# A change to a kernel

A Trainium2 kernel in raw Bass. Each change is traced through the code before it is run; then its result is given, and at the end why.

## The inputs

From the reference program:

~~~python
kernel_name = 'mk_hybrid_d1_jaxref_r8_c2da5f'
~~~

The reference program's inputs, by name, type and shape:

~~~text
L0_attn_a_x: float32 [16, 512, 128]
L0_attn_a_ln0_w: float32 [128]
L0_attn_a_ln0_b: float32 [128]
L0_attn_a_ln1_w: float32 [4, 128]
L0_attn_a_ln1_b: float32 [4, 128]
L0_attn_a_ln2_w: float32 [4, 128]
L0_attn_a_ln2_b: float32 [4, 128]
L0_attn_a_time_decay: float32 [4, 128]
L0_attn_a_time_first: float32 [4, 128]
L0_attn_a_tmk: float32 [4, 128]
L0_attn_a_tmv: float32 [4, 128]
L0_attn_a_tmr: float32 [4, 128]
L0_attn_a_Wk: float32 [4, 128, 128]
L0_attn_a_Wv: float32 [4, 128, 128]
L0_attn_a_Wr: float32 [4, 128, 128]
L0_attn_a_Wo: float32 [4, 128, 128]
L0_attn_a_cmk: float32 [4, 128]
L0_attn_a_cmr: float32 [4, 128]
L0_attn_a_Wck: float32 [4, 512, 128]
L0_attn_a_Wcv: float32 [4, 128, 512]
L0_attn_a_Wcr: float32 [4, 128, 128]
L0_attn_b_w_qkv: float32 [192, 128]
L0_attn_b_w_out: float32 [128, 64]
L0_attn_b_b_out: float32 [128]
L0_ffn_w_gate: float32 [352, 128]
L0_ffn_w_up: float32 [352, 128]
L0_ffn_w_down: float32 [128, 352]
~~~

## The kernel

This version passes the check below. Parts that the changes do not touch are left out, as marked.

~~~python
from contextlib import ExitStack
import concourse.bass as bass
from concourse import mybir
F32 = mybir.dt.float32
U32 = mybir.dt.uint32
I32 = mybir.dt.int32
ALU = mybir.AluOpType
ACT = mybir.ActivationFunctionType
AX = mybir.AxisListType.X
L, NB, T, C, F, I, D = 4, 16, 512, 128, 512, 352, 64
NT = T // 128
NR = L * NB
EPS = 1e-5
JUST_OVER_1 = 1.0 + 2.0 ** -22
SIXTH_UP, LEAST_UP = JUST_OVER_1 / 6.0, JUST_OVER_1 * 1e-12
MAGIC = 1.5 * 2.0 ** 22
STEP, FLOOR = 2.0 ** 22, 1.25 * 2.0 ** 22
# ... lines 18 to 24 stand in the diff
KC = [(0, 128), (128, 128), (256, 96)]
Q_AT = 58
FFN_AT = NR + 5
LN2_LAG = 6
EARLY = 10
ATT_AT, FFN2_AT = FFN_AT + 16, FFN_AT + 25
TICKS = FFN2_AT + 35
class Waits:
    def __init__(self, engine):
        self.engine, self.seen = engine, {}
    def wait_ge(self, semaphore, value):
        if value > self.seen.get(semaphore, 0):
            self.seen[semaphore] = value
            self.engine.wait_ge(semaphore, value)
class Steps:
    def __init__(self, semaphore):
        self.semaphore, self.n = semaphore, 0
    def next(self):
        self.n += 1
        return self.semaphore, 1
    def so_far(self):
        return self.semaphore, self.n
class Bank:
    def __init__(self, ap):
        self.ap, self.until = ap, (None, 0)
    def hand_over(self, semaphore, value):
        before, self.until = self.until, (semaphore, value)
        return before
def hybrid_program(nc, x_in, weights, vecs, rows, fp4w, qkv, wout, mask, ident, out):
    ctx = ExitStack()
    with ctx:
        def sb(name, shape, dt=F32):
            return ctx.enter_context(nc.sbuf_tensor(name, shape, dt))
        def ring(name, n, shape):
            return [sb(f"{name}{k}", shape) for k in range(n)]
# ... lines 60 to 81 stand in the diff
        WU = sb("WU", [128, I])
        WD = sb("WD", [128, 3, 128])
        wqkv = sb("wqkv", [64, 3, 128])
        AW = sb("AW", [128, 2, 128])
        wo_s = sb("wo_s", [64, 128])
        msk = sb("msk", [128, 128])
        idn = sb("idn", [128, 128])
        mhalf = sb("mhalf", [128, 2 * NT])
        ps = ctx.enter_context(nc.psum_tensor("ps", [128, 8, 512], F32))
        bank = [Bank(ps[:, k, :]) for k in range(8)]
# ... lines 92 to 99 stand in the diff
        dh1, dh2 = ring("dh1", 2, [128, T]), ring("dh2", 2, [128, T])
        xt, xk, xc, cr = [ring(k, 2, [128, T]) for k in ("xt", "xk", "xc", "cr")]
        kf = ring("kf", 3, [128, 4, T])
        big = sb("big", [128, 4, T])
        Wl = [W[:, l, :] for l in range(L)]
        hh = [Wl[k][:, 0:NT * I] for k in range(3)]
        qw, qm, qt = Wl[0][:, 0:NQ], Wl[1][:, 0:NQ], Wl[2][:, 0:NQ]
        hq = [[Wl[3][:, k * T:(k + 1) * T] for k in range(3)], [ed[0][:, 0, :], ed[0][:, 1, :], ed[1][:, 0, :]]]
# ... lines 108 to 116 stand in the diff
        iz = xi
        xsc = ring("xsc", 2, [128, 2, 32])
# ... lines 119 to 143 stand in the diff
        q_steps, q_y, q_xq, q_turned, wg_done, wu_done, wd_done = [sem(k) for k in (
            "q_steps", "q_y", "q_xq", "q_turned", "wg", "wu", "wd")]
        aw_mm, aw_done = sem("aw_mm"), sem("aw")
        f_res, fx_am, fx_s, fx_ri, fx_y, fx_m, fx_t, fx_q, fx_xq, f_turned, fx_done = [sem(k) for k in (
            "f_res", "fx_am", "fx_s", "fx_ri", "fx_y", "fx_m", "fx_t", "fx_q", "fx_xq", "f_turned", "fx")]
        g_mm, u_mm, silu_done, hu_done, fh_am, fh_s, fh_ri = [sem(k) for k in (
# ... lines 150 to 155 left out
        sim_mm, msk_done, amax_done, ap_done, ari_done, p_turned, pt_done, pv_mm, a_x = [sem(k) for k in (
            "sim_mm", "msk", "amax", "ap", "ari", "p_turned", "pt", "pv_mm", "a_x")]
        chunk = lambda a, j: a[:, j * 128:(j + 1) * 128]
        by_tok = lambda a: a[:, :].rearrange("p (j c) -> p j c", j=NT)
        to_toks = lambda k: row[:, k:k + 1, :].to_broadcast([128, NT, 128])
# ... lines 161 to 180 stand in the diff
                    last = e.bn_stats(g.of(g.st, n)[:, 2 * k:2 * k + 2, :].rearrange("p a s -> p (a s)"),
                                      src[:, k * 256:(k + 1) * 256].rearrange("p (a c) -> p c a", a=2))
# ... lines 183 to 205 stand in the diff
                return e.tensor_reduce(am, values, AX, ALU.max, apply_absolute_value=True)
            def block_scale(s, am):
                return e.tensor_scalar(s, am, SIXTH_UP, LEAST_UP, ALU.mult, ALU.max)
# ... lines 209 to 217 left out
            def weights_rounded(u):
                if u == 0:
# ... lines 220 to 228 left out
                    e.tensor_tensor(qt, qt, qm, ALU.subtract).then_inc(q_steps, 1)
            def init_stats(b):
                if 0 <= b < NB:
                    w.wait_ge(x_here[b if b < 4 else 3 + b // 4], 16 if b < 4 else 64)
                    stats(n_in, b, X[b])
            def init_affine(b):
# ... lines 235 to 262 stand in the diff
                    e.tensor_tensor_scan(pp[r % 2][:, 1:T + 1], col(wneg, r).to_broadcast([128, T]), pK[:, :], -1e38,
                                         ALU.add, ALU.max).then_inc(pp_done, 1)
            def sub_d(r):
                if 0 <= r < NR:
                    w.wait_ge(args_done, r - 1)
# ... lines 268 to 278 stand in the diff
                    w.wait_ge(v_mm, r + 1)
                    w.wait_ge(p_done, r - 1)
                    e.tensor_tensor(rv[r % 2][:, :], er[r % 2][:, :], pV[:, :], ALU.mult).then_inc(rv_done, 1)
# ... lines 282 to 307 left out
            def gated(r):
                if 0 <= r < NR:
# ... lines 310 to 312 left out
                    e.scalar_tensor_tensor(out=p[r % 2][:, :], in0=pV[:, :], scalar=1.0, in1=rv[r % 2][:, :],
                                           op0=ALU.add, op1=ALU.mult).then_inc(p_done, 1)
            def rwkv(r):
                if 0 <= r < NR:
# ... lines 317 to 326 stand in the diff
                    stats(n_2, r, X[r % NB])
            def mix_k(r):
                if 0 <= r < NR:
                    w.wait_ge(kf_mm[3], r - 1)
                    w.wait_ge(dh2_done, r + 1)
# ... lines 332 to 427 left out
            def a_add(n):
                if n in range(NB):
# ... lines 430 to 432 left out
                    for j in range(NT):
                        last = e.scalar_tensor_tensor(
                            out=chunk(X[n], j), in0=chunk(pKV, j), scalar=sm[n % 2][:, 0, j:j + 1], in1=chunk(X[n], j),
                            op0=ALU.mult, op1=ALU.add)
                    last.then_inc(a_x, 1)
            prepare_vectors()
            for t in range(TICKS):
                fh_sub(ffn_job(t - 7), 1)
# ... lines 441 to 447 stand in the diff
                bn1(t - 2)
# ... lines 449 to 456 left out
                gated(t - 6)
# ... lines 458 to 473 stand in the diff
                fx_scale(ffn_job(t - 2))
                mul_up(ffn_job(t - 5), 3)
# ... lines 476 to 487 stand in the diff
                mul_s1(t - 5)
                fh_inverse(ffn_job(t - 5))
                a_mask(att_job(t - 5), 0)
        def gpsimd():
            e = nc.gpsimd
            w, own = Waits(e), Steps(sem("gpsimd_steps"))
# ... lines 494 to 498 left out
            def roots(rs, st, done, scale=1.0, eps=EPS):
                k = st.shape[1]
                w.wait_ge(consts, PADS)
                e.tensor_scalar(rs[:, 2, :], st[:, :, 2], scale / 128.0, eps, ALU.mult, ALU.add).then_inc(*own.next())
                e.tensor_scalar(rs[:, 1, :], st[:, :, 1], -1.0, None, ALU.mult)
                w.wait_ge(*own.so_far())
                e.tensor_tensor(rs[:, 0, :], rs[:, 2, :], mhalf[:, 0:k], ALU.pow).then_inc(*own.next())
                w.wait_ge(*own.so_far())
                e.tensor_tensor(rs[:, 1, :], rs[:, 1, :], rs[:, 0, :], ALU.mult).then_inc(done, 1)
# ... lines 508 to 514 left out
            def weights_divided(u):
                if u == 0:
                    w.wait_ge(q_steps, 3)
                    e.tensor_tensor(blocks(qw), blocks(qw), spread(wsc[:, 0, :], NQ // 16), ALU.mult).then_inc(q_y, 1)
            def weights_scaled(u):
# ... lines 520 to 539 stand in the diff
                    w.wait_ge(bb_done, r + 1)
                    e.tensor_tensor(er[r % 2][:, :], er[r % 2][:, :], bb[r % 2][:, 0:T], ALU.add).then_inc(den_done, 1)
# ... lines 542 to 601 left out
            for t in range(TICKS):
# ... lines 603 to 614 left out
                fh_scaled(ffn_job(t - 9), 1)
# ... lines 616 to 622 stand in the diff
                weights_scaled(t - Q_AT - 5)
        def scalar():
            e = nc.scalar
            w = Waits(e)
            def normalise(g, n, src, dst):
                rs = g.of(g.rs, n)
                w.wait_ge(g.nr, n + g.lag + 1)
                for j in range(NT):
                    last = e.activation(chunk(dst, j), chunk(src, j), ACT.Identity, bias=rs[:, 1, j:j + 1],
                                        scale=rs[:, 0, j:j + 1])
                last.then_inc(g.z, 1)
# ... lines 634 to 636 left out
            def weights_kept():
                for n, (dst, scale, done) in enumerate(((WG, 1.0, wg_done), (WU, 1.0, wu_done))):
                    w.wait_ge(q_turned, n + 1)
                    e.activation(dst[:, :], pT[:, 0:I], ACT.Copy, scale=scale).then_inc(done, 1)
                w.wait_ge(q_turned, 3)
                for n, (o, k) in enumerate(KC):
# ... lines 643 to 672 stand in the diff
                    w.wait_ge(*lent_V[r])
                    w.wait_ge(r_mm, r + 1)
# ... lines 675 to 681 stand in the diff
                    e.activation(ed[r % 2][:, 0, :], dd[r % 2][:, :], ACT.Relu, bias=col(ew, r))
                    e.activation(ed[r % 2][:, 1, :], dd[r % 2][:, :], ACT.Relu, bias=col(wneg, r), scale=-1.0).then_inc(args_done, 1)
            def exp_d(r):
                if 0 <= r < NR:
                    w.wait_ge(*lent_T[r])
                    w.wait_ge(args_done, r + 1)
                    e.activation(pT[:, :], ed[r % 2][:, 0, :], ACT.Exp, scale=-1.0).then_inc(ed_done, 1)
            def exp_k(r):
                if 0 <= r < NR:
                    w.wait_ge(args_done, r + 1)
                    e.activation(ed[r % 2][:, 1, :], ed[r % 2][:, 1, :], ACT.Exp, scale=-1.0).then_inc(ek_done, 1)
# ... lines 693 to 699 stand in the diff
                    w.wait_ge(den_done, r + 1)
                    e.activation(rc[r % 2][:, :], er[r % 2][:, :].bitcast(I32), ACT.Exp, bias=SEED,
                                 scale=-LN2 / 2.0 ** 23).then_inc(seed_done, 1)
            def square_1(r):
                if 0 <= r < NR:
# ... lines 705 to 714 stand in the diff
                    w.wait_ge(xc_done, r - 1)
                    w.wait_ge(turned2, r + 1)
                    e.activation(h2[r % 2][:, 1:T + 1], pT[:, :], ACT.Identity, bias=v_of(r, LN2B),
                                 scale=v_of(r, LN2W)).then_inc(h2_done, 1)
# ... lines 719 to 729 left out
            def tanh_c(r):
                if 0 <= r < NR:
                    w.wait_ge(x_done, r - 1)
                    w.wait_ge(cr_mm, r + 1)
                    e.activation(cr[r % 2][:, :], pR[:, :], ACT.Tanh, scale=0.5).then_inc(cr_done, 1)
# ... lines 735 to 743 stand in the diff
                if n in range(2 * NB):
                    w.wait_ge(argr_done, NR)
                    w.wait_ge(args_done, NR)
                    w.wait_ge(u_mm, NT * n - NT)
# ... lines 748 to 808 left out
            def a_exp(n, i):
                if n in range(NB):
                    size, s = (i + 1) * 128, sm[n % 2]
# ... lines 812 to 816 left out
            def keep_pt(n, j):
                if n in range(NB):
                    w.wait_ge(pv_mm, n - 1)
                    w.wait_ge(p_turned, NT * n + j + 1)
# ... lines 821 to 835 stand in the diff
                relu(t - 11, 2)
# ... lines 837 to 839 left out
                keep_pt(att_job(t - 7), 1)
# ... lines 841 to 847 stand in the diff
                keep_ag(att_job(t - 5))
# ... lines 849 to 851 left out
                keep_ax(att_job(t - 4))
# ... lines 853 to 859 stand in the diff
                init_z(t - 1)
# ... lines 861 to 869 left out
        def tensor():
# ... lines 871 to 876 left out
            def weights_turned():
                w.wait_ge(q_xq, 1)
                for n, (off, done) in enumerate(((Q_G, wg_done), (Q_U, wu_done))):
                    w.wait_ge(*bT.hand_over(done, 1))
                    for o, k in KC:
                        last = e.transpose(pT[:, o:o + k], qw[0:k, off + o:off + o + 128], idn[0:k, 0:k])
                    last.then_inc(q_turned, 1)
                w.wait_ge(*bT.hand_over(wd_done, 1))
                for o, k in KC:
                    last = e.transpose(pT[0:k, o:o + 128], qw[:, Q_D + o:Q_D + o + k], idn[:, :])
                last.then_inc(q_turned, 1)
            def folded():
                w.wait_ge(att_here, 48)
                w.wait_ge(*bT.hand_over(aw_done, 1))
                e.matmul(pT[:, 0:128], wqkv[:, 0, :], wqkv[:, 1, :], start=True, stop=True)
                e.matmul(pT[:, 128:256], wqkv[:, 2, :], wo_s[:, :], start=True, stop=True).then_inc(aw_mm, 1)
            def weights_in(u):
# ... lines 894 to 899 stand in the diff
                    w.wait_ge(*bT.hand_over(h1_done, r + 1))
                    w.wait_ge(n_1.z, r + 1)
                    turn(pT, z1[r % 2], turned1)
            def keys(r):
                if 0 <= r < NR:
                    w.wait_ge(*bK.hand_over(d_done, r + 1))
                    w.wait_ge(w_here[r // NB], 16)
# ... lines 907 to 932 stand in the diff
            def lend_T(r):
                if 0 <= r < NR:
                    lent_T[r] = bT.hand_over(aa_done, r + 1)
            def lend_V(r):
                if 0 <= r < NR:
                    lent_V[r] = bV.hand_over(p_done, r + 1)
# ... lines 939 to 950 stand in the diff
                    w.wait_ge(*bT.hand_over(h2_done, r + 1))
                    w.wait_ge(n_2.z, r + 1)
                    turn(pT, z2[r % 2], turned2)
# ... lines 954 to 958 left out
            def ff_gate(r):
                if 0 <= r < NR:
                    w.wait_ge(*bR.hand_over(cr_done, r + 1))
                    w.wait_ge(xc_done, r + 1)
                    for j in range(NT):
                        last = e.matmul(chunk(pR, j), chunk(xc[r % 2], j), w_of(r, WCR), start=True, stop=True)
                    last.then_inc(cr_mm, 1)
            def ff_values(r, half):
                if 0 <= r < NR:
# ... lines 968 to 973 stand in the diff
                                            start=f == 0 and j == 0, stop=f == 3, skip_group_check=True)
                    if half:
                        last.then_inc(kv_mm, 1)
# ... lines 977 to 1049 left out
            def p_turn(n, j):
                if n in range(NB):
                    w.wait_ge(*bY[j].hand_over(pt_done, NT * n + j + 1))
                    w.wait_ge(ap_done, NT * n + NT)
                    for i in range(j, NT):
                        last = e.transpose(chunk(pY[j], i), P[n % 2][:, i, j * 128:(j + 1) * 128], idn[:, :])
                    last.then_inc(p_turned, 1)
            def p_values(n):
                if n in range(NB):
                    w.wait_ge(*bKV.hand_over(a_x, n + 1))
                    w.wait_ge(av_done, n + 1)
                    w.wait_ge(pt_done, NT * n + NT)
                    for i in range(NT):
                        for j in range(i + 1):
# ... lines 1064 to 1069 stand in the diff
                keys(t - 6)
# ... lines 1071 to 1096 left out
                a_keys(att_job(t - 5))
# ... lines 1098 to 1103 stand in the diff
                ff_values(t - 12, 1)
# ... lines 1105 to 1113 left out
        def sync():
            e = nc.sync
            w = Waits(e)
            for b in range(NB):
# ... lines 1118 to 1121 left out
                if b % 4 == 1:
                    e.dma_start(W[:, b // 4, :], weights[:, b // 4, :]).then_inc(w_here[b // 4], 16)
            for d, s in ((wqkv[:, :, :], qkv), (wo_s[:, :], wout), (msk[:, :], mask)):
                e.dma_start(d, s).then_inc(att_here, 16)
            w.wait_ge(kv_mm, NB)
# ... lines 1127 to 1133 stand in the diff
                w.wait_ge(f_x, NB + n + 1)
                e.dma_start(out[n].rearrange("(j p) c -> p j c", p=128), by_tok(X[n])).then_inc(stored, 16)
# ... lines 1136 to 1150 left out
    vecs = np.stack([a(n) for n in ("ln1_w", "ln1_b", "ln2_w", "ln2_b", "time_decay", "time_first", "tmk", "tmv",
                                    "tmr", "cmk", "cmr")]).transpose(2, 0, 1)
    rows = np.stack([np.broadcast_to(v, (128, 128)) for v in (a("ln0_w"), a("ln0_b"), g["L0_attn_b_b_out"])], axis=1)
# ... lines 1154 to 1171 left out
~~~

## The check

Each version is built for the chip and then run in the instruction-level simulator with its race detector on. The run must end, and the outputs must be finite and agree with the reference within bounds. A version can fail by a data race, a semaphore race, a deadlock, NaN or inf, wrong values, a read of memory that it has not written, or a refusal by the build. The simulator fills memory that was never written with NaN and refuses most reads of bytes that still belong to an earlier tile. The race detector takes semaphore waits and drains, with what follows from them, as order. Queue order serves between TensorE's matmuls and transposes, except in the row-tile case below; on another engine it does not order a compute instruction's write after an earlier compute instruction's read, whatever the distance. It also counts as data races, when nothing orders them, two engines on one PSUM bank and 32-partition quadrant, reads included; two matmuls from different row tiles of one tiling mode into one bank and quadrant; and two Pool instructions in which different Q7 cores both read or both write the same 16 partitions, the cores being counted from each operand's start partition. A wait on an engine's compute instruction covers its earlier compute instructions. Most reads of SBUF or PSUM bytes last written under another tensor's name are refused, padding included.

## Change 1, to the kernel above

~~~diff
--- before.py
+++ after.py
@@ -18,7 +18,9 @@
 LN2 = 0.6931471805599453
 SEED = LN2 * (127.0 - 0.04367744889921346)
 CUBIC, LEAD = 0.9991106956842978, 1.000889996847986
-CAP = 30.0
+CAP, BIG = 30.0, 3.0e38
+ROOT_SEED = LN2 * 63.5 - 0.18117945103602753
+ROOT_B, ROOT_C, ROOT_R = 1.2010822484555626, 1.4256689734683168, 1.8119322349731568
 WK, WV, WR, WO, WCK, WCR, WCV, NW = 0, 1, 2, 3, 4, 8, 9, 13
 LN1W, LN1B, LN2W, LN2B, TD, TF, TMK, TMV, TMR, CMK, CMR, NV = range(12)
 Q_G, Q_U, Q_D, NQ = 0, 384, 768, 1120
@@ -60,22 +62,22 @@
         def sem(name):
             return ctx.enter_context(nc.semaphore("s_" + name))
         class Norm:
-            def __init__(self, name, size, lag=0, beside=None):
+            def __init__(self, name, size, lag=0, beside=None, rows=3, cols=NT):
                 self.size, self.lag = size, lag
                 self.stats, self.z = sem(name + "_stats"), sem(name + "_z")
                 if beside:
                     self.nr, self.st2, self.rs2, at = beside.nr, beside.st2, beside.rs2, NT
                 else:
                     self.nr, at = sem(name + "_nr"), 0
-                    self.st2, self.rs2 = ring(name + "_st", size, [128, 2 * NT, 3]), ring(name + "_rs", size, [128, 3, 2 * NT])
+                    self.st2, self.rs2 = ring(name + "_st", size, [128, cols, 3]), ring(name + "_rs", size, [128, rows, cols])
                 self.st, self.rs = [k[:, at:at + NT, :] for k in self.st2], [k[:, :, at:at + NT] for k in self.rs2]
                 self.of = lambda r, n: r[(n + lag) % size]
         X = [sb(f"X{b}", [128, T]) for b in range(NB)]
         W = sb("W", [128, L, NW * 128])
-        W2 = sb("W2", [128, L, 128])
         vec = sb("vec", [128, NV, L])
         ew = sb("ew", [128, L])
         wneg = sb("wneg", [128, L])
+        capt = sb("capt", [128, L])
         omt = sb("omt", [128, 3, L])
         row = sb("row", [128, 3, 128])
         WG = sb("WG", [128, I])
@@ -92,8 +94,9 @@
         bT, bK, bV, bO, bF0, bF1, bR, bKV = bank
         pT, pK, pV, pO, pF0, pF1, pR, pKV = [k.ap for k in bank]
         z1, z2 = ring("z1", 2, [128, T]), ring("z2", 2, [128, T])
-        h1, h2 = ring("h1", 3, [128, T + 1]), ring("h2", 2, [128, T + 1])
+        h1, h2 = ring("h1", 2, [128, T + 1]), ring("h2", 2, [128, T + 1])
         sr, p = ring("sr", 3, [128, T]), ring("p", 2, [128, T])
+        xv = ring("xv", 2, [128, T])
         pp, aa, bb = [ring(k, 2, [128, T + 1]) for k in ("pp", "aa", "bb")]
         dd, ed, er = ring("d", 2, [128, T]), ring("ed", 2, [128, 2, T]), ring("er", 2, [128, T])
         s1, rv, rc, ag = [ring(k, 2, [128, T]) for k in ("s1", "rv", "rc", "ag")]
@@ -108,9 +111,9 @@
         fz, fx, th = z1 + [h1[0][:, 0:T]], dd, er
         bX, pX, bG, pG, bU, pU = bK, pK, [bV, bF0], [pV, pF0], [bO, bF1], [pO, pF1]
         pM = ps[:, 6:8, 0:I]
-        lent_T, lent_O, lent_V, lent_X, lent_Y, lent_M = {}, {}, {}, {}, {}, {}
+        lent_T, lent_O, lent_P, lent_V, lent_X, lent_Y, lent_M = {}, {}, {}, {}, {}, {}, {}
         az, ax, av = z2, xc, sr
-        WE = big[:, 0, :].rearrange("p (k c) -> p k c", k=4)
+        WE = big[:, 0:2, :].rearrange("p a (k c) -> p (a k) c", k=4)
         P, PT = [kf[1], big], [kf[2], kf[0]]
         bS, pS, bY, pY = [bF0, bF1, bR, bF0], [pF0, pF1, pR, pF0], [bT, bO, bT, bO], [pT, pO, pT, pO]
         xi = ring("xi", 2, [128, T])
@@ -119,25 +122,24 @@
         hsc, ham = ring("hsc", 2, [128, 2, 88]), ring("ham", 2, [128, 11, 9])
         wsc = sb("wsc", [128, 2, 70])
         sm = ring("sm", 2, [128, 3, NT])
-        n_in, n_1 = Norm("in", 2), Norm("ln1", 3)
+        n_in, n_1 = Norm("in", 2), Norm("ln1", 3, rows=7, cols=2 * NT)
         n_2 = Norm("ln2", 3, LN2_LAG, n_1)
         n_f, n_a = Norm("ff", 2), Norm("at", 2)
         x_here = [sem(f"x_here{b}") for b in range(4)] + [sem(f"x_here{4 * b}_on") for b in range(1, 4)]
         w_here = [sem(f"w_here{l}") for l in range(L)]
         small_here, att_here, fp4_here, stored = sem("small_here"), sem("att_here"), sem("fp4_here"), sem("stored")
         xi_here = [sem("xi_here0"), sem("xi_here1")]
-        consts, ew_done, wneg_done, omt_done, w_mixed, we_done = [sem(k) for k in (
-            "consts", "ew", "wneg", "omt", "w_mixed", "we")]
-        in_w, in_x = sem("in_w"), sem("in_x")
-        turned1, h1_done, dh1_done, xt_done, xr_done, k_done, v_mm, r_mm, sr_done = [sem(k) for k in (
-            "turned1", "h1", "dh1", "xt", "xr", "k", "v_mm", "r_mm", "sr")]
+        consts, ew_done, vecs_done, w_mixed, we_done = [sem(k) for k in ("consts", "ew", "vecs", "w_mixed", "we")]
+        in_x, root_v_done, root_seeded = sem("in_x"), sem("root_v"), sem("root_seed")
+        turned1, h1_done, dh1_done, xt_done, xr_done, xv_done, k_done, v_mm, r_mm, sr_done = [sem(k) for k in (
+            "turned1", "h1", "dh1", "xt", "xr", "xv", "k", "v_mm", "r_mm", "sr")]
         pp_done, d_done, args_done, argr_done, ed_done, ek_done, er_done = [sem(k) for k in (
             "pp", "d", "args", "argr", "ed", "ek", "er")]
         rv_done, s1_done, bb_done, aa_done, den_done, seed_done, y_done, ps_done, sq1_done = [sem(k) for k in (
             "rv", "s1", "bb", "aa", "den", "seed", "y", "ps", "sq1")]
         u_done, num_done, p_done, rwkv_done = [sem(k) for k in ("u", "num", "gated", "rwkv")]
-        wo_mm, xa_done, turned2, h2_done, dh2_done, xk_done, xc_done = [sem(k) for k in (
-            "wo_mm", "xa", "turned2", "h2", "dh2", "xk", "xc")]
+        xp_done, wo_mm, xa_done, turned2, h2_done, dh2_done, xk_done, xc_done = [sem(k) for k in (
+            "xp", "wo_mm", "xa", "turned2", "h2", "dh2", "xk", "xc")]
         kf_mm, relu_done = [[sem(f"{k}{f}") for f in range(4)] for k in ("kf_mm", "relu")]
         sq_done = [sem("kfsq0"), sem("kfsq1")]
         cr_mm, cr_done, kv_mm, gate_done, x_done = [sem(k) for k in ("cr_mm", "cr", "kv_mm", "gate", "x")]
@@ -161,20 +163,24 @@
         blocks = lambda a: a.rearrange("p (k b) -> p k b", b=16)
         spread = lambda s, n: s.unsqueeze(2).to_broadcast([128, n, 16])
         w_of = lambda r, k: W[:, r // NB, k * 128:(k + 1) * 128]
-        w2_of = lambda r: W2[:, r // NB, :]
         v_of = lambda r, k: vec[:, k, r // NB:r // NB + 1]
         col = lambda a, r: a[:, r // NB:r // NB + 1]
         halves = lambda a, k: a[:, k * 2 * I:(k + 1) * 2 * I]
         by_two = lambda a: a.rearrange("p (a b) -> p a b", a=2)
-        PADS = 1 + 11
-        W_OPS = 4
+        PADS = 1 + 10
+        VECS = 3
+        W_OPS = 2
         def ffn_job(t):
             return t - FFN_AT if FFN_AT <= t < FFN_AT + NB else t - FFN2_AT + NB if FFN2_AT <= t < FFN2_AT + NB else None
         def att_job(t):
             return t - ATT_AT if ATT_AT <= t < ATT_AT + NB else None
+        def root_slot(s):
+            lo, hi = 0 if s < NR else NT, 2 * NT if s >= LN2_LAG else NT
+            return n_1.rs2[s % 3][:, :, lo:hi], n_1.st2[s % 3][:, lo:hi, :]
         def vector():
             e = nc.vector
-            w = Waits(e)
+            w, own = Waits(e), Steps(sem("vector_steps"))
+            root_a_at, root_h_at, root_t_at, root_w_at, root_y_at = {}, {}, {}, {}, {}
             def stats(g, n, src):
                 w.wait_ge(g.nr, n + g.lag - g.size + 1)
                 for k in range(NT // 2):
@@ -183,23 +189,21 @@
                 last.then_inc(g.stats, 1)
             def prepare_vectors():
                 w.wait_ge(small_here, 48)
-                e.tensor_scalar(omt[:, :, :], vec[:, TMK:TMR + 1, :], -1.0, 1.0, ALU.mult, ALU.add).then_inc(omt_done, 1)
+                e.tensor_scalar(omt[:, :, :], vec[:, TMK:TMR + 1, :], -1.0, 1.0, ALU.mult, ALU.add).then_inc(vecs_done, 1)
+                e.tensor_scalar(capt[:, :], vec[:, TF, :], -1.0, CAP, ALU.mult, ALU.add).then_inc(vecs_done, 1)
                 w.wait_ge(ew_done, 1)
-                e.tensor_scalar(wneg[:, :], ew[:, :], -1.0, None, ALU.mult).then_inc(wneg_done, 1)
+                e.tensor_scalar(wneg[:, :], ew[:, :], -1.0, None, ALU.mult).then_inc(vecs_done, 1)
             def prepare(u):
                 if u in (0, 4, 8, 12):
                     prepare_layer(u // 4)
             def prepare_layer(l):
                 wk = lambda k, n=1: W[:, l, k * 128:(k + n) * 128]
                 w.wait_ge(w_here[l], 16)
-                w.wait_ge(omt_done, 1)
-                e.tensor_scalar(W2[:, l, :], wk(WV), omt[:, TMV - TMK, l:l + 1], None, ALU.mult).then_inc(w_mixed, 1)
                 e.tensor_scalar(wk(WO), wk(WO), -0.5 * LEAD, None, ALU.mult).then_inc(w_mixed, 1)
                 e.tensor_scalar(wk(WCV, 4), wk(WCV, 4), 0.5, None, ALU.mult).then_inc(w_mixed, 1)
-                w.wait_ge(w_mixed, W_OPS * l + 1)
-                e.tensor_scalar(wk(WV), wk(WV), vec[:, TMV, l:l + 1], None, ALU.mult).then_inc(w_mixed, 1)
                 if l == 0:
-                    for k, (matrix, mix) in enumerate(((WK, TMK), (WR, TMR))):
+                    w.wait_ge(vecs_done, 1)
+                    for k, (matrix, mix) in enumerate(((WK, TMK), (WV, TMV), (WR, TMR))):
                         e.tensor_scalar(WE[:, 2 * k, :], wk(matrix), vec[:, mix, 0:1], None, ALU.mult)
                         e.tensor_scalar(WE[:, 2 * k + 1, :], wk(matrix), omt[:, mix - TMK, 0:1], None, ALU.mult).then_inc(we_done, 1)
             def block_max(am, values):
@@ -235,28 +239,83 @@
                 if 0 <= b < NB:
                     w.wait_ge(small_here, 48)
                     w.wait_ge(n_in.z, b + 1)
-                    e.tensor_tensor(by_tok(iz[b % 2]), by_tok(iz[b % 2]), to_toks(0), ALU.mult).then_inc(in_w, 1)
-                    w.wait_ge(in_w, b + 1)
+                    e.tensor_tensor(by_tok(iz[b % 2]), by_tok(iz[b % 2]), to_toks(0), ALU.mult).then_inc(in_x, 1)
+                    w.wait_ge(in_x, 2 * b + 1)
                     e.tensor_tensor(by_tok(X[b]), by_tok(iz[b % 2]), to_toks(1), ALU.add).then_inc(in_x, 1)
             def bn1(r):
                 if 0 <= r < NR:
-                    w.wait_ge(in_x if r < NB else x_done, r % NB + 1 if r < NB else r - NB + 1)
+                    w.wait_ge(in_x if r < NB else x_done, 2 * r + 2 if r < NB else r - NB + 1)
                     stats(n_1, r, X[r % NB])
+            def root_v(s):
+                if 0 <= s < NR + LN2_LAG:
+                    rs, st = root_slot(s)
+                    w.wait_ge(n_1.stats, min(s + 1, NR))
+                    w.wait_ge(n_2.stats, s - LN2_LAG + 1)
+                    w.wait_ge(root_seeded, s - 2)
+                    e.tensor_scalar(rs[:, 2, :], st[:, :, 2], 1.0 / 128.0, EPS, ALU.mult, ALU.add).then_inc(root_v_done, 1)
+            def root_a(s):
+                if 0 <= s < NR + LN2_LAG:
+                    rs, _ = root_slot(s)
+                    w.wait_ge(root_seeded, s + 1)
+                    e.scalar_tensor_tensor(out=rs[:, 5, :], in0=rs[:, 2, :], scalar=-1.0, in1=rs[:, 3, :],
+                                           op0=ALU.mult, op1=ALU.mult).then_inc(*own.next())
+                    root_a_at[s] = own.so_far()
+            def root_h(s):
+                if 0 <= s < NR + LN2_LAG:
+                    rs, _ = root_slot(s)
+                    w.wait_ge(*root_a_at[s])
+                    e.tensor_tensor(rs[:, 4, :], rs[:, 5, :], rs[:, 3, :], ALU.mult).then_inc(*own.next())
+                    root_h_at[s] = own.so_far()
+            def root_t(s):
+                if 0 <= s < NR + LN2_LAG:
+                    rs, _ = root_slot(s)
+                    w.wait_ge(*root_h_at[s])
+                    e.scalar_tensor_tensor(out=rs[:, 5, :], in0=rs[:, 4, :], scalar=ROOT_B, in1=rs[:, 4, :],
+                                           op0=ALU.add, op1=ALU.mult).then_inc(*own.next())
+                    root_t_at[s] = own.so_far()
+            def root_w(s):
+                if 0 <= s < NR + LN2_LAG:
+                    rs, _ = root_slot(s)
+                    w.wait_ge(*root_t_at[s])
+                    e.scalar_tensor_tensor(out=rs[:, 6, :], in0=rs[:, 5, :], scalar=ROOT_C, in1=rs[:, 3, :],
+                                           op0=ALU.add, op1=ALU.mult).then_inc(*own.next())
+                    root_w_at[s] = own.so_far()
+            def root_y(s):
+                if 0 <= s < NR + LN2_LAG:
+                    rs, _ = root_slot(s)
+                    w.wait_ge(n_1.z, min(s - 2, NR))
+                    w.wait_ge(n_2.z, s - LN2_LAG - 2)
+                    w.wait_ge(*root_w_at[s])
+                    e.scalar_tensor_tensor(out=rs[:, 0, :], in0=rs[:, 4, :], scalar=ROOT_R, in1=rs[:, 6, :],
+                                           op0=ALU.add, op1=ALU.mult).then_inc(*own.next())
+                    root_y_at[s] = own.so_far()
+            def root_m(s):
+                if 0 <= s < NR + LN2_LAG:
+                    rs, st = root_slot(s)
+                    w.wait_ge(*root_y_at[s])
+                    e.scalar_tensor_tensor(out=rs[:, 1, :], in0=st[:, :, 1], scalar=-1.0, in1=rs[:, 0, :],
+                                           op0=ALU.mult, op1=ALU.mult).then_inc(n_1.nr, 1)
             def mix_t(r):
                 if EARLY <= r < NR:
                     w.wait_ge(k_done, r - 1)
                     w.wait_ge(dh1_done, r + 1 - EARLY)
-                    e.scalar_tensor_tensor(out=xt[r % 2][:, :], in0=dh1[r % 2][:, :], scalar=v_of(r, TMK), in1=h1[r % 3][:, 0:T],
+                    e.scalar_tensor_tensor(out=xt[r % 2][:, :], in0=dh1[r % 2][:, :], scalar=v_of(r, TMK), in1=h1[r % 2][:, 0:T],
                                            op0=ALU.mult, op1=ALU.add).then_inc(xt_done, 1)
             def mix_rt(r):
                 if EARLY <= r < NR:
                     w.wait_ge(r_mm, r - 2)
                     w.wait_ge(dh1_done, r + 1 - EARLY)
-                    e.scalar_tensor_tensor(out=sr[r % 3][:, :], in0=dh1[r % 2][:, :], scalar=v_of(r, TMR), in1=h1[r % 3][:, 0:T],
+                    e.scalar_tensor_tensor(out=sr[r % 3][:, :], in0=dh1[r % 2][:, :], scalar=v_of(r, TMR), in1=h1[r % 2][:, 0:T],
                                            op0=ALU.mult, op1=ALU.add).then_inc(xr_done, 1)
+            def mix_v(r):
+                if EARLY <= r < NR:
+                    w.wait_ge(v_mm, r - 1)
+                    w.wait_ge(dh1_done, r + 1 - EARLY)
+                    e.scalar_tensor_tensor(out=xv[r % 2][:, :], in0=dh1[r % 2][:, :], scalar=v_of(r, TMV), in1=h1[r % 2][:, 0:T],
+                                           op0=ALU.mult, op1=ALU.add).then_inc(xv_done, 1)
             def scan_pp(r):
                 if 0 <= r < NR:
-                    w.wait_ge(wneg_done, 1)
+                    w.wait_ge(vecs_done, VECS)
                     w.wait_ge(consts, PADS)
                     w.wait_ge(d_done, r - 1)
                     w.wait_ge(k_done, r + 1)
@@ -268,11 +327,6 @@
                     w.wait_ge(argr_done, r - 1)
                     w.wait_ge(pp_done, r + 1)
                     e.tensor_tensor(dd[r % 2][:, :], pK[:, :], pp[r % 2][:, 0:T], ALU.subtract).then_inc(d_done, 1)
-            def arg_r(r):
-                if 0 <= r < NR:
-                    w.wait_ge(rwkv_done, r - 1)
-                    w.wait_ge(d_done, r + 1)
-                    e.tensor_scalar(er[r % 2][:, :], dd[r % 2][:, :], v_of(r, TF), CAP, ALU.add, ALU.min).then_inc(argr_done, 1)
             def mul_rv(r):
                 if 0 <= r < NR:
                     w.wait_ge(er_done, r + 1)
@@ -317,10 +371,6 @@
                     w.wait_ge(u_done, r + 1)
                     e.scalar_tensor_tensor(out=rc[r % 2][:, :], in0=er[r % 2][:, :], scalar=2.0, in1=pO[:, :],
                                            op0=ALU.subtract, op1=ALU.mult).then_inc(rwkv_done, 1)
-            def add_xa(r):
-                if 0 <= r < NR:
-                    w.wait_ge(wo_mm, r + 1)
-                    e.tensor_tensor(X[r % NB][:, :], X[r % NB][:, :], pO[:, :], ALU.add).then_inc(xa_done, 1)
             def bn2(r):
                 if 0 <= r < NR:
                     w.wait_ge(xa_done, r + 1)
@@ -441,7 +491,6 @@
                 scan_bb(t - 6)
                 a_max(att_job(t - 6), 0)
                 scan_aa(t - 6)
-                add_xa(t - 8)
                 f_bn(ffn_job(t + 1))
                 a_mask(att_job(t - 6), 1)
                 gate(t - 12)
@@ -458,16 +507,19 @@
                 sub_d(t - 5)
                 mul_u(t - 7)
                 bn2(t - 8)
+                root_v(t - 2)
                 rwkv(t - 7)
                 fx_max(ffn_job(t - 2))
                 a_bn(att_job(t - 2))
                 init_stats(t)
+                root_a(t - 2)
                 a_add(att_job(t - 7))
                 fx_add(ffn_job(t - 3))
                 mul_up(ffn_job(t - 5), 1)
                 fx_sub(ffn_job(t - 3))
+                root_h(t - 2)
                 mix_t(t - 4)
-                arg_r(t - 5)
+                root_t(t - 2)
                 fh_add(ffn_job(t - 6), 0)
                 init_affine(t - 1)
                 mul_up(ffn_job(t - 5), 2)
@@ -476,12 +528,16 @@
                 fh_sub(ffn_job(t - 6), 0)
                 weights_scales(t - Q_AT + 4)
                 fh_max(ffn_job(t - 5))
+                root_w(t - 2)
                 mix_r(t - 9)
+                root_y(t - 2)
                 mix_rt(t - 5)
+                mix_v(t - 5)
                 fx_inverse(ffn_job(t - 2))
                 prepare(t - 2)
                 weights_rounded(t - Q_AT - 3)
                 fh_scale(ffn_job(t - 5))
+                root_m(t - 2)
                 mix_k(t - 9)
                 fh_add(ffn_job(t - 6), 1)
                 mul_rv(t - 5)
@@ -520,20 +576,33 @@
                 if u == 0:
                     w.wait_ge(q_steps, 7)
                     e.tensor_tensor(blocks(qw), blocks(qt), spread(wsc[:, 1, :], NQ // 16), ALU.mult).then_inc(q_xq, 1)
-            def rsqrts(s):
-                if 0 <= s < NR + LN2_LAG:
-                    lo, hi = 0 if s < NR else NT, 2 * NT if s >= LN2_LAG else NT
-                    w.wait_ge(n_1.z, min(s - 2, NR))
-                    w.wait_ge(n_2.z, s - LN2_LAG - 2)
-                    w.wait_ge(n_1.stats, min(s + 1, NR))
-                    w.wait_ge(n_2.stats, s - LN2_LAG + 1)
-                    roots(n_1.rs2[s % 3][:, :, lo:hi], n_1.st2[s % 3][:, lo:hi, :], n_1.nr)
+            def normalise(g, n, src, dst):
+                rs = g.of(g.rs, n)
+                w.wait_ge(g.nr, n + g.lag + 1)
+                for j in range(NT):
+                    last = e.tensor_scalar(chunk(dst, j), chunk(src, j), rs[:, 0, j:j + 1], rs[:, 1, j:j + 1], ALU.mult, ALU.add)
+                last.then_inc(g.z, 1)
+            def norm1(r):
+                if 0 <= r < NR:
+                    w.wait_ge(turned1, r - 1)
+                    normalise(n_1, r, X[r % NB], z1[r % 2])
+            def norm2(r):
+                if 0 <= r < NR:
+                    w.wait_ge(turned2, r - 1)
+                    normalise(n_2, r, X[r % NB], z2[r % 2])
             def sub_dh1(r):
                 if EARLY <= r < NR:
                     w.wait_ge(xt_done, r - 1 - EARLY)
                     w.wait_ge(xr_done, r - 1 - EARLY)
+                    w.wait_ge(xv_done, r - 1 - EARLY)
                     w.wait_ge(h1_done, r + 1)
-                    e.tensor_tensor(dh1[r % 2][:, :], h1[r % 3][:, 1:T + 1], h1[r % 3][:, 0:T], ALU.subtract).then_inc(dh1_done, 1)
+                    e.tensor_tensor(dh1[r % 2][:, :], h1[r % 2][:, 1:T + 1], h1[r % 2][:, 0:T], ALU.subtract).then_inc(dh1_done, 1)
+            def arg_r(r):
+                if 0 <= r < NR:
+                    w.wait_ge(vecs_done, VECS)
+                    w.wait_ge(rwkv_done, r - 1)
+                    w.wait_ge(d_done, r + 1)
+                    e.tensor_scalar(er[r % 2][:, :], dd[r % 2][:, :], col(capt, r), -BIG, ALU.min, ALU.max).then_inc(argr_done, 1)
             def add_den(r):
                 if 0 <= r < NR:
                     w.wait_ge(rv_done, r + 1)
@@ -616,7 +685,9 @@
                 add_den(t - 8)
                 add_xb(t - 14)
                 sub_dh(t - 11)
-                rsqrts(t - 4)
+                arg_r(t - 7)
+                norm1(t - 5)
+                norm2(t - 10)
                 init_rsqrt(t - 2)
                 fh_divided(ffn_job(t - 8), 1)
                 f_rsqrt(ffn_job(t - 2))
@@ -643,30 +714,34 @@
                     last = e.activation(WD[0:k, n, :], pT[0:k, o:o + 128], ACT.Copy)
                 last.then_inc(wd_done, 1)
             def folded_kept():
-                w.wait_ge(aw_mm, 1)
+                w.wait_ge(aw_mm, 2)
                 e.activation(AW[:, :, :], pT[:, 0:256].rearrange("p (a b) -> p a b", a=2), ACT.Copy).then_inc(aw_done, 1)
+            def root_seed(s):
+                if 0 <= s < NR + LN2_LAG:
+                    rs, _ = root_slot(s)
+                    w.wait_ge(n_1.nr, s - 2)
+                    w.wait_ge(root_v_done, s + 1)
+                    e.activation(rs[:, 3, :], rs[:, 2, :].bitcast(I32), ACT.Exp, bias=ROOT_SEED,
+                                 scale=-LN2 / 2.0 ** 24).then_inc(root_seeded, 1)
             def init_z(b):
                 if 0 <= b < NB:
-                    w.wait_ge(in_x, b - 1)
+                    w.wait_ge(in_x, 2 * b - 2)
                     normalise(n_in, b, X[b], iz[b % 2])
             def weights_out(u):
                 if u == 0:
                     weights_kept()
                     folded_kept()
-            def norm1(r):
-                if 0 <= r < NR:
-                    w.wait_ge(turned1, r - 1)
-                    normalise(n_1, r, X[r % NB], z1[r % 2])
             def keep_h1(r):
                 if 0 <= r < NR:
                     w.wait_ge(consts, PADS)
-                    w.wait_ge(v_mm, r - 2)
-                    w.wait_ge(k_done, min(r - 2, EARLY))
-                    w.wait_ge(r_mm, min(r - 2, EARLY))
-                    w.wait_ge(xt_done, r - 2 - EARLY)
-                    w.wait_ge(xr_done, r - 2 - EARLY)
+                    for early_use in (k_done, v_mm, r_mm):
+                        w.wait_ge(early_use, min(r - 1, EARLY))
+                    w.wait_ge(dh1_done, r - 1 - EARLY)
+                    w.wait_ge(xt_done, r - 1 - EARLY)
+                    w.wait_ge(xr_done, r - 1 - EARLY)
+                    w.wait_ge(xv_done, r - 1 - EARLY)
                     w.wait_ge(turned1, r + 1)
-                    e.activation(h1[r % 3][:, 1:T + 1], pT[:, :], ACT.Identity, bias=v_of(r, LN1B),
+                    e.activation(h1[r % 2][:, 1:T + 1], pT[:, :], ACT.Identity, bias=v_of(r, LN1B),
                                  scale=v_of(r, LN1W)).then_inc(h1_done, 1)
             def tanh_r(r):
                 if 0 <= r < NR:
@@ -675,7 +750,7 @@
                     e.activation(pV[:, :], pR[:, :], ACT.Tanh, scale=0.5).then_inc(sr_done, 1)
             def args(r):
                 if 0 <= r < NR:
-                    w.wait_ge(wneg_done, 1)
+                    w.wait_ge(vecs_done, VECS)
                     w.wait_ge(s1_done, r - 1)
                     w.wait_ge(bb_done, r - 1)
                     w.wait_ge(d_done, r + 1)
@@ -693,7 +768,7 @@
             def exp_r(r):
                 if 0 <= r < NR:
                     w.wait_ge(argr_done, r + 1)
-                    e.activation(er[r % 2][:, :], er[r % 2][:, :], ACT.Exp).then_inc(er_done, 1)
+                    e.activation(er[r % 2][:, :], er[r % 2][:, :], ACT.Exp, bias=v_of(r, TF)).then_inc(er_done, 1)
             def seeds(r):
                 if 0 <= r < NR:
                     w.wait_ge(wo_mm, r - 1)
@@ -705,10 +780,15 @@
                     w.wait_ge(*lent_O[r])
                     w.wait_ge(y_done, r + 1)
                     e.activation(pO[:, :], er[r % 2][:, :], ACT.Square, bias=-1.0).then_inc(sq1_done, 1)
-            def norm2(r):
-                if 0 <= r < NR:
-                    w.wait_ge(turned2, r - 1)
-                    normalise(n_2, r, X[r % NB], z2[r % 2])
+            def put_xa(r):
+                if 0 <= r < NR:
+                    w.wait_ge(*lent_P[r])
+                    w.wait_ge(in_x if r < NB else x_done, 2 * r + 2 if r < NB else r - NB + 1)
+                    e.activation(pO[:, :], X[r % NB][:, :], ACT.Copy).then_inc(xp_done, 1)
+            def keep_xa(r):
+                if 0 <= r < NR:
+                    w.wait_ge(wo_mm, r + 1)
+                    e.activation(X[r % NB][:, :], pO[:, :], ACT.Copy).then_inc(xa_done, 1)
             def keep_h2(r):
                 if 0 <= r < NR:
                     w.wait_ge(xk_done, r - 1)
@@ -735,9 +815,10 @@
             def f_z(n):
                 if n in range(2 * NB):
                     w.wait_ge(turned1, NR)
-                    w.wait_ge(v_mm, NR)
                     w.wait_ge(xt_done, NR - EARLY)
                     w.wait_ge(xr_done, NR - EARLY)
+                    w.wait_ge(xv_done, NR - EARLY)
+                    w.wait_ge(dh1_done, NR - EARLY)
                     w.wait_ge(f_turned, n - 2)
                     normalise(n_f, n, X[n % NB], fz[n % 3])
             def keep_fx(n):
@@ -821,15 +902,18 @@
                     e.activation(PT[n % 2][:, j, j * 128:T], pY[j][:, j * 128:T], ACT.Copy).then_inc(pt_done, 1)
             prepare_vectors()
             for t in range(TICKS):
+                root_seed(t - 3)
                 square(t - 12, 1)
                 args(t - 6)
                 tanh_c(t - 11)
                 silu(ffn_job(t - 5), 0)
                 fh_magic(ffn_job(t - 7), 1)
                 seeds(t - 7)
+                put_xa(t - 8)
                 keep_hq(ffn_job(t - 8), 1)
                 f_z(ffn_job(t - 2))
                 keep_h1(t - 4)
+                keep_xa(t - 8)
                 exp_r(t - 6)
                 exp_k(t - 6)
                 exp_d(t - 6)
@@ -841,7 +925,6 @@
                 a_exp(att_job(t - 6), 0)
                 keep_av(att_job(t - 6))
                 weights_out(t - Q_AT - 15)
-                norm2(t - 9)
                 square(t - 11, 0)
                 keep_pt(att_job(t - 7), 2)
                 keep_pt(att_job(t - 7), 3)
@@ -853,7 +936,6 @@
                 keep_hq(ffn_job(t - 8), 2)
                 a_exp(att_job(t - 6), 3)
                 fx_magic(ffn_job(t - 3))
-                norm1(t - 3)
                 silu(ffn_job(t - 5), 1)
                 fh_magic(ffn_job(t - 6), 0)
                 silu(ffn_job(t - 5), 2)
@@ -894,6 +976,10 @@
                 if u == 0:
                     weights_turned()
                     folded()
+            def written_once():
+                w.wait_ge(*bO.hand_over(aw_mm, 1))
+                w.wait_ge(w_here[0], 16)
+                e.matmul(pO[:, :], w_of(0, WK), W[:, 0, 0:T], start=True, stop=True).then_inc(aw_mm, 1)
             def turn1(r):
                 if 0 <= r < NR:
                     w.wait_ge(small_here, 48)
@@ -907,26 +993,31 @@
                     if r < EARLY:
                         w.wait_ge(we_done, 1)
                         w.wait_ge(h1_done, r + 1)
-                        e.matmul(pK[:, :], WE[:, 0, :], h1[r % 3][:, 1:T + 1], start=True, stop=False)
-                        e.matmul(pK[:, :], WE[:, 1, :], h1[r % 3][:, 0:T], start=False, stop=True).then_inc(k_done, 1)
+                        e.matmul(pK[:, :], WE[:, 0, :], h1[r % 2][:, 1:T + 1], start=True, stop=False)
+                        e.matmul(pK[:, :], WE[:, 1, :], h1[r % 2][:, 0:T], start=False, stop=True).then_inc(k_done, 1)
                     else:
                         w.wait_ge(xt_done, r + 1 - EARLY)
                         e.matmul(pK[:, :], w_of(r, WK), xt[r % 2][:, :], start=True, stop=True).then_inc(k_done, 1)
             def values(r):
                 if 0 <= r < NR:
                     w.wait_ge(*bV.hand_over(s1_done, r + 1))
-                    w.wait_ge(w_mixed, W_OPS * (r // NB + 1))
-                    w.wait_ge(h1_done, r + 1)
-                    e.matmul(pV[:, :], w_of(r, WV), h1[r % 3][:, 1:T + 1], start=True, stop=False)
-                    e.matmul(pV[:, :], w2_of(r), h1[r % 3][:, 0:T], start=False, stop=True).then_inc(v_mm, 1)
-            def receptance(r):
-                if 0 <= r < NR:
-                    w.wait_ge(*bR.hand_over(sr_done, r + 1))
+                    w.wait_ge(w_here[r // NB], 16)
                     if r < EARLY:
                         w.wait_ge(we_done, 2)
                         w.wait_ge(h1_done, r + 1)
-                        e.matmul(pR[:, :], WE[:, 2, :], h1[r % 3][:, 1:T + 1], start=True, stop=False)
-                        e.matmul(pR[:, :], WE[:, 3, :], h1[r % 3][:, 0:T], start=False, stop=True).then_inc(r_mm, 1)
+                        e.matmul(pV[:, :], WE[:, 2, :], h1[r % 2][:, 1:T + 1], start=True, stop=False)
+                        e.matmul(pV[:, :], WE[:, 3, :], h1[r % 2][:, 0:T], start=False, stop=True).then_inc(v_mm, 1)
+                    else:
+                        w.wait_ge(xv_done, r + 1 - EARLY)
+                        e.matmul(pV[:, :], w_of(r, WV), xv[r % 2][:, :], start=True, stop=True).then_inc(v_mm, 1)
+            def receptance(r):
+                if 0 <= r < NR:
+                    w.wait_ge(*bR.hand_over(sr_done, r + 1))
+                    if r < EARLY:
+                        w.wait_ge(we_done, 3)
+                        w.wait_ge(h1_done, r + 1)
+                        e.matmul(pR[:, :], WE[:, 4, :], h1[r % 2][:, 1:T + 1], start=True, stop=False)
+                        e.matmul(pR[:, :], WE[:, 5, :], h1[r % 2][:, 0:T], start=False, stop=True).then_inc(r_mm, 1)
                     else:
                         w.wait_ge(xr_done, r + 1 - EARLY)
                         e.matmul(pR[:, :], w_of(r, WR), sr[r % 3][:, :], start=True, stop=True).then_inc(r_mm, 1)
@@ -939,12 +1030,16 @@
             def lend_O(r):
                 if 0 <= r < NR:
                     lent_O[r] = bO.hand_over(rwkv_done, r + 1)
+            def lend_P(r):
+                if 0 <= r < NR:
+                    lent_P[r] = bO.hand_over(xa_done, r + 1)
             def output(r):
                 if 0 <= r < NR:
-                    w.wait_ge(*bO.hand_over(xa_done, r + 1))
+                    w.wait_ge(xp_done, r + 1)
                     w.wait_ge(rwkv_done, r + 1)
+                    w.wait_ge(w_mixed, W_OPS * (r // NB + 1))
                     for j in range(NT):
-                        last = e.matmul(chunk(pO, j), chunk(rc[r % 2], j), w_of(r, WO), start=True, stop=True)
+                        last = e.matmul(chunk(pO, j), chunk(rc[r % 2], j), w_of(r, WO), start=False, stop=True, skip_group_check=True)
                     last.then_inc(wo_mm, 1)
             def turn2(r):
                 if 0 <= r < NR:
@@ -968,6 +1063,7 @@
                     if half == 0:
                         w.wait_ge(*bKV.hand_over(gate_done, r + 1))
                     w.wait_ge(sq_done[half], r + 1)
+                    w.wait_ge(w_mixed, W_OPS * (r // NB + 1))
                     for f in (2 * half, 2 * half + 1):
                         for j in range(NT):
                             last = e.matmul(chunk(pKV, j), kf[r % 3][:, f, j * 128:(j + 1) * 128], w_of(r, WCV + f),
@@ -1064,6 +1160,7 @@
                             last = e.matmul(chunk(pKV, i), PT[n % 2][:, j, i * 128:(i + 1) * 128], chunk(av[n % 3], j),
                                             start=j == 0, stop=j == i)
                     last.then_inc(pv_mm, 1)
+            written_once()
             for t in range(TICKS):
                 lend_T(t - 7)
                 f_gate(ffn_job(t - 6), 1)
@@ -1098,6 +1195,7 @@
                 turn1(t - 4)
                 values(t - 6)
                 ff_keys(t - 11, 3)
+                lend_P(t - 9)
                 lend_O(t - 8)
                 output(t - 8)
                 p_turn(att_job(t - 7), 2)
@@ -1127,7 +1225,7 @@
             w.wait_ge(cr_mm, NB)
             e.dma_start(qw, fp4w).then_inc(fp4_here, 16)
             for n in range(NB):
-                w.wait_ge(in_x, NB)
+                w.wait_ge(in_x, 2 * NB)
                 w.wait_ge(f_res, n - 1)
                 e.dma_start(by_tok(xi[n % 2]), x_in[n].rearrange("(j p) c -> p j c", p=128)).then_inc(xi_here[n % 2], 16)
             for n in range(NB):
~~~

### Trace

1. Inventory, in diff order.
 - Constants: `BIG`, `ROOT_*` added.
 - `Norm`: gains `rows`, `cols`. `W2` removed, `capt` [128, L] added.
 - `h1` goes from 3 to 2 slots; new `xv` ring of 2.
 - `lent_P` added; `WE` widens from 4 to 8 blocks of 128 over `big[:, 0:2]`.
 - `n_1` gets 7 rows. Semaphores: `vecs_done` (3), `in_x` now two per job, `root_v_done`, `root_seeded`, `xv_done`, `xp_done`.
 - Constants `PADS` = 11, `W_OPS` = 2; `root_slot` added.
 - Vector: `prepare_vectors`, `prepare_layer`, `root_v/a/h/t/w/y/m` and `mix_v` change or appear; `arg_r` and `add_xa` leave; schedule edited.
 - Pool: `rsqrts` leaves; `norm1`, `norm2`, `arg_r` arrive; `sub_dh1` gains a wait.
 - Scalar: `root_seed`, `put_xa`, `keep_xa` arrive; `keep_h1`, `exp_r`, `f_z`, `folded_kept` change; `norm1/2` leave.
 - Tensor: `written_once`, `lend_P`; `values`, `receptance`, `output`, `ff_values` change.
 - Sync: `in_x` threshold 2 * NB.

2. Space. `W2` returns 4*128*4 = 2048 bytes and one `h1` slot 513*4 = 2052. `xv` takes 4096, `capt` 16, and the wider `rs2` of three slots takes 3*4*8*4 = 384, while `in`, `ff` and `at` norms shrink from 8 to 4 columns. The net growth is negligible.

3. `in_x` counts. Job b gives increments 2b+1 and 2b+2. `init_affine` waits `2 * b + 1`, `bn1` waits `2 * r + 2`, `init_z(b)` waits `2 * b - 2`, which is the completion of job b-2. For b=2 that is 2, both operations of job 0. The counts agree.

4. Root chain, s=0. `root_v` writes row 2 after `n_1.stats` 1; `root_seed` waits `root_v_done` 1 and writes row 3; `root_a` waits `root_seeded` 1 and writes row 5. `root_h` writes 4, `root_t` rewrites 5 after `root_h` completed, `root_w` writes 6, `root_y` writes 0, `root_m` writes 1, each behind an own-step wait. At s=3 the slot repeats: `root_v` waits `root_seeded` 1, `root_seed` waits `n_1.nr` 1, and `root_y` waits `n_1.z` 1. The Vector reads of slot 0 were completed before `root_m(0)` by the chain of waits. At s=69 only the upper half is used, and `min(s + 1, NR)` caps at 64. Is row 2 read before written in the half that joins at s=6? `root_slot` gives the same lo:hi to all steps of one s, and `bn2(0)` at tick 8 stands just before `root_v(6)`. No gap.

5. `h1` with two slots. `keep_h1(2)` waits `k_done`, `v_mm`, `r_mm` at 1, freeing slot 0. For r=20 it waits `dh1_done` 9, which is `sub_dh1(18)` (the ninth from 10), and `xt`, `xr`, `xv` 9. The reads of `h1[0]` by job 18 are complete. `f_z` takes `h1[0]` behind all four at NR-EARLY = 54. Ordered.

6. Bank O. `lend_O(0)` receives `(aw_mm, 1)`, and `lend_P(0)` at tick 9 receives `(rwkv_done, 1)`, so `put_xa(0)` waits for the last reader, then `output(0)` waits `xp_done` 1. `lend_O(1)`, also at tick 9 but after `lend_P(0)`, receives `(xa_done, 1)`. The last `lend_P(63)` is at tick 72.

7. Does `start=False` in `output` add to the Copy? The Trainium skill's PSUM page says engine writes neither set nor clear the written bits, and a matmul without the first flag adds where they are set. `written_once` sets all 512 columns over 128 partitions, and the printed uses of `pO` in the rwkv phase clear none of them. The accumulate works.

8. Operands of `written_once`: `e.matmul(pO[:, :], w_of(0, WK), W[:, 0, 0:T], start=True, stop=True)`. T = 512, so the moving operand covers columns 0..511 of layer 0. The constants are WK=0, WV=1, WR=2, WO=3, so columns 384..511 are WO. It waits `w_here[0]` at 16, so the bytes are written. Does anything rewrite them meanwhile?

9. `prepare_layer(0)` on Vector: `w.wait_ge(w_here[l], 16)`, then `e.tensor_scalar(wk(WO), wk(WO), -0.5 * LEAD, ...)`. This writes columns 384..511 in place. The function is printed whole and has no wait on `aw_mm`. `prepare(t - 2)` runs it at t=2.

10. Could an earlier Vector wait imply the matmul's end? At ticks 0 to 2 Vector waits on `small_here`, `ew_done`, x loads, `n_in.nr` (Pool), `n_in.z` (Scalar) and, through `root_a(0)`, `root_seeded` 1. Scalar reaches `root_seed(0)` at tick 3, before `keep_h1(0)` at tick 4 and `put_xa(0)` at tick 8. The earlier Scalar items are preparation and `init_z`, whose printed waits are on Vector and Pool. Jobs consuming PE results need a non-negative index and are later. The first printed consumer of `aw_mm` 1 is `square_1(0)`, far later.

11. The reverse direction: PE issues `written_once` before the tick loop, and `output`'s wait on `w_mixed` follows it. So neither the PE read precedes the Vector write by a wait, nor the write the read. Both hang only from `w_here[0]`. The two accesses overlap in 128 partitions by 128 columns and are unordered.

12. Remaining places. `mix_v` waits `v_mm` r-1 and `dh1_done`; `values(10)` waits `xv_done` 1. `WE` blocks 0..5 are written with `we_done` 1, 2, 3 before their matmuls. `arg_r` on Pool waits `rwkv_done` r-1 and `d_done`, and its two-scalar form reads SBUF only. `folded_kept` waits `aw_mm` 2, the second increment, ordered after the first on PE. The tick offsets of Pool `norm1(t - 5)` against `root_m(t - 2)` show no circular wait.

13. Weighing. The product of `written_once` is discarded as a value, so the numbers would hold even if the race were met. Yet the detector goes by semaphore order, and the WO columns are read by PE and written by Vector with nothing between. This is present on every schedule and belongs to the first ticks, ahead of anything in the bank O or root paths. The forecast is a data race on `W[:, 0, 384:512]`.

Verdict before the run: it fails with a data race (chance of passing: 4 in 100).

### Result

The version failed with a data race.

~~~text
RaceCondition: Single-core race (core 0)
WRITE(W) without proper synchronization with prior op READ(W) which is PE instruction #1, but this WRITE is only synchronized with PE instructions through #0.
Prior Instruction I-50 :  PE Matmult wait:S[s_w_here0]>=16 out=[dt.float32@ps_set+1536:[[4096, 128], [1, 512]]] in=[dt.float32@W_set:[[6656, 128], [1, 512]], dt.float32@W_set:[[6656, 128], [1, 128]]] start_tensor_calc=True stop_tensor_calc=True tile_size=(128, 128) tile_position=(0, 0)  update:S[s_aw_mm]++1
Current Instruction I-6382 : DVE TensorScalarPtr wait:S[s_w_here0]>=16 out=[dt.float32@W_set+384:[[6656, 128], [1, 128]]] in=[dt.float32@W_set+384:[[6656, 128], [1, 128]], -0.500444998423993] op0=AluOpType.mult reverse0=False op1=AluOpType.bypass reverse1=False apply_transpose=False is_tensor_scalar_addr=False is_scalar_tensor_tensor=False is_tensor_tensor_scan=False negate_second_output=False  update:S[s_w_mixed]++1
~~~

## Trying a fix

Steps 8 to 11 found this fault: PE instruction #1 is `written_once`, whose moving operand reads `W[:, 0, 0:T]`; the DVE write at `W_set+384` with scalar -0.500444998423993 is the WO scaling, and both only wait for `s_w_here0`. The four WCK blocks supply 512 loaded columns that `prepare_layer` leaves alone.

~~~diff
--- before.py
+++ after.py
@@ -980,5 +980,5 @@
                 w.wait_ge(*bO.hand_over(aw_mm, 1))
                 w.wait_ge(w_here[0], 16)
-                e.matmul(pO[:, :], w_of(0, WK), W[:, 0, 0:T], start=True, stop=True).then_inc(aw_mm, 1)
+                e.matmul(pO[:, :], w_of(0, WK), W[:, 0, WCK * 128:WCR * 128], start=True, stop=True).then_inc(aw_mm, 1)
             def turn1(r):
                 if 0 <= r < NR:
~~~

WCK is 4 and WCR is 8, so the operand spans columns 512 to 1023, exactly 512 wide, and every column of bank O is still written. In `W`, `prepare_layer` writes only WO (384 to 511) and WCV (1152 to 1663). The later load over `qw` waits for `cr_mm`, which PE raises afterwards. No count or space changes. What remains is a second fault in the large change, perhaps in left-out lines, that this race hid. Chance of passing: 85 in 100.

The patched version passed the check.

The run confirms that moving the operand to the WCK columns removes the race; it was not run on a chip. The patch cures the fault: `written_once` no longer reads bytes that `prepare_layer` scales, and no wait was added. It gives up nothing of the change, since `written_once` still writes all 512 columns of bank O. The printed code shows no other place that needs the same mending.

## Why change 1 failed

The rule comes from the check: a write after another engine's read needs semaphore order, and a shared wait on the load gives the two accesses none between themselves. The scaling of WO also stands in the passing kernel. There no such early matmul exists, and the printed PE read of WO, in `output`, comes later behind Vector's work.

On a chip the numbers would not be harmed (not run). The racing matmul's product is discarded: `square_1` and `put_xa` overwrite `pO` before it is used. The PSUM page has any matmul write set the bits, whatever the data, and a PE read does not alter Vector's result.

The trace in hindsight. The forecast was right, and by the real cause. Steps 8 and 9 decided it, and they hold. One aside in step 2 is off: its sizes, with 576 bytes saved in the three smaller norms, sum to 180 bytes fewer per partition, not to a net growth, which changes nothing in the verdict. `root_a(0)` and `prepare(0)` both fall at tick 2, `root_seed(0)` at Scalar's tick 3, and `bn2(0)` meets `root_v(6)` at tick 8. Step 13 is therefore wrong to put the race ahead of anything in the root path: Vector issues `root_v(0)` to `root_y(0)` before `prepare(0)` in tick 2. They bring no order after `written_once`, so the forecast stands. Step 10 ruled out an indirect wait although parts of the Scalar and Pool loops are left out; the message settles that. Step 7's claim that nothing clears bank O's bits also leans partly on left-out lines. The patched version, which keeps `start=False` in `output`, supports it in the simulator only.

To carry over. When a dummy matmul is added only to set PSUM written bits, check every column its operands read against the writes of other engines, in-place ones included: a discarded product still counts as a read that must be ordered.
